# A change to a kernel

A Trainium2 kernel in raw Bass. Each change is traced through the code before it is run; then its result is given, and at the end why.

## The inputs

From the reference program:

~~~python
kernel_name = 'mk_gps_d1_gnn_r8_8b9cd9'
~~~

The reference program's inputs, by name, type and shape:

~~~text
x: float32 [6250, 512]
src: int32 [100000]
dst: int32 [100000]
L0_gnn_W_self: float32 [512, 512]
L0_gnn_W_neigh: float32 [512, 512]
L0_gnn_bias: float32 [512]
L0_gnn_gamma: float32 [512]
L0_gnn_beta: float32 [512]
L0_mix_w_qkv: float32 [1536, 512]
L0_mix_w_out: float32 [512, 512]
L0_mix_b_out: float32 [512]
L0_ffn_gate_w: float32 [8, 512]
L0_ffn_gate_b: float32 [8]
L0_ffn_sw1: float32 [2, 256, 512]
L0_ffn_sb1: float32 [2, 256]
L0_ffn_sw2: float32 [2, 512, 256]
L0_ffn_sb2: float32 [2, 512]
L0_ffn_rw1: float32 [8, 256, 512]
L0_ffn_rb1: float32 [8, 256]
L0_ffn_rw2: float32 [8, 512, 256]
L0_ffn_rb2: float32 [8, 512]
~~~

## The kernel

This version passes the check below. Parts that the changes do not touch are left out, as marked.

~~~python
from contextlib import ExitStack
import concourse.bass as bass
from concourse import mybir
ALU = mybir.AluOpType
ACT = mybir.ActivationFunctionType
AX_X = mybir.AxisListType.X
F32 = mybir.dt.float32
F16 = mybir.dt.float16
I32 = mybir.dt.int32
U32 = mybir.dt.uint32
RMAX = bass.bass_isa.ReduceOp.max
N, D = 6250, 512
E_EDGES = 100000
T = 125
NT = N // T
G = 2
NG = NT // G
GT = G * T
# ... lines 19 to 24 left out
NS = 2
FC = (NS + NE) * FE // 128
CH = 256
# ... lines 28 to 33 stand in the diff
EPS = 1e-5
XS = 2048.0
QS = 16384.0
KVQ, SN, W1, W2, GW, HB, MH = range(7)
PER2 = FC // KC
# ... lines 39 to 45 stand in the diff
    yd = nc.dram_tensor("yd", [MAXS * CH, D], F32).ap()
    with ExitStack() as ctx:
        def sb(name, shape, dt):
            return ctx.enter_context(nc.sbuf_tensor(name, shape, dt))
        names = """
# ... lines 51 to 56 left out
            k_ps k_neg v_ps k_exp k_relu v_sb kf ksum_add ctx_ps
            ksum_ps m_ps ctx_sb ksum_sb kinv_set beta_set mf_set mf_max mh_all mh_scale mh_hi mh_done
            xt_in xg_in q_ps q_neg q_exp q_relu q_phi q_u den_ps q_den q_rec q_hat q_hi q_lo
# ... lines 60 to 68 stand in the diff
            return [sem[name + "0"], sem[name + "1"]]
        Wsn = sb("Wsn", [128, 2, 8, D], F16)
        Wq = sb("Wq", [128, 2, KC, D], F16)
# ... lines 72 to 87 left out
        iota_i = sb("iota_i", [128, T], I32)
        iota_f = sb("iota_f", [128, T], F32)
        iota_e = sb("iota_e", [128, NE], F32)
        ebuf = [sb(f"ebuf{j}", [128, 2 * SLOTS], I32) for j in range(G)]
# ... lines 92 to 95 left out
        after = ohs[0:T, 0:2 * 3 * 2 * NT].bitcast(F32).rearrange("p (r n) -> p r n", r=3)
# ... lines 97 to 103 left out
        sv = sb("sv", [128, 8], F32)
        S_KV, S_Q, S_H, S_W1, S_W2, S_G, S_ATT = range(7)
        ksum = sb("ksum", [128, KC], F32)
        kinv = sb("kinv", [128, KC], F32)
        sched = sb("sched", [1, 2, 64], I32)
# ... lines 109 to 116 left out
        gi = sb("gi", [T, 2, 8], U32)
# ... lines 118 to 123 left out
        before = sb("before", [T, NE], F16)
        place = sb("place", [T, 2, NE], F32)
        placed = sb("placed", [T, 2, 2, NE], F32)
        posf = sb("posf", [T, 2, 2], F32)
        posi = sb("posi", [T, 2, 2], I32)
# ... lines 129 to 137 stand in the diff
        idx = sb("idx", [128, 2], I32)
        sched2 = sb("sched2", [T, 16], I32)
        RING = SLOTS * 2 * D // 2
        region1 = sb("region1", [128, RING], F32)
        ring = region1[:, :].bitcast(F16).rearrange("p (s n) -> p s n", s=SLOTS)
        at = [0]
        def carve(region, n, dt=F32, parts=128):
            words = n if dt == F32 else n // 2
            v = region[0:parts, at[0]:at[0] + words]
            at[0] += words
            assert at[0] <= region.shape[1]
            return v if dt == F32 else v.bitcast(dt)
        xa = [carve(region1, D, parts=T) for _ in range(2)]
        xn = [carve(region1, D, parts=T) for _ in range(2)]
        tab = [carve(region1, 2 * D, F16, T) for _ in range(2)]
        xT = carve(region1, 2 * KC * GT, F16).rearrange("p (s k n) -> p s k n", s=2, k=KC)
        ke = [carve(region1, D, parts=T) for _ in range(2)]
        kr = [carve(region1, D, parts=T) for _ in range(2)]
        kf = [carve(region1, D, parts=T) for _ in range(2)]
        vf = [carve(region1, D, parts=T) for _ in range(2)]
        kacc = carve(region1, D, parts=T)
        at[0] = 0
        tg = carve(region1, 2 * 2 * D, F16).rearrange("p (c n) -> p c n", c=2)
        tTc = carve(region1, 2 * KC * CH, F16).rearrange("p (s k n) -> p s k n", s=2, k=KC)
        gelc = carve(region1, 2 * CH).rearrange("p (c n) -> p c n", c=2)
# ... lines 163 to 168 stand in the diff
        WoutT = carve(region2, KC * D).rearrange("p (k n) -> p k n", k=KC)
        ctxT = carve(region2, KC * 128).rearrange("p (k n) -> p k n", k=KC)
        Mf = carve(region2, KC * D).rearrange("p (k n) -> p k n", k=KC)
        cnt = carve(region2, 64)
        thr = carve(region2, 64)
        row = carve(region2, 8 * 64, parts=1).rearrange("p (r n) -> p r n", r=8)
        tri = carve(region2, 128)
        d_f = carve(region2, EC)
        junk = carve(region2, EC)
        at[0] = 0
        d_i = carve(region2, EC).bitcast(I32)
        n_i = carve(region2, EC).bitcast(I32)
        at[0] = 0
        xg = carve(region2, G * D, parts=T).rearrange("p (j n) -> p j n", j=G)
        xTg = carve(region2, 2 * KC * GT, F16).rearrange("p (s k n) -> p s k n", s=2, k=KC)
        qe = carve(region2, KC * GT).rearrange("p (k n) -> p k n", k=KC)
        hh = carve(region2, G * D)
        qr = hh[:, 0:KC * GT].rearrange("p (k n) -> p k n", k=KC)
        hh = hh[0:T, :].rearrange("p (j n) -> p j n", j=G)
        qh = carve(region2, 2 * KC * GT, F16).rearrange("p (s k n) -> p s k n", s=2, k=KC)
        mean = carve(region2, G * D, parts=T).rearrange("p (j n) -> p j n", j=G)
# ... lines 190 to 204 stand in the diff
            return bank[b][:, 0:2 * GT].rearrange("p (c n) -> p c n", c=2)
        def four(b):
            return bank[b][:, 0:KC * T].rearrange("p (c n) -> p c n", c=KC)
        def parts16(b, n):
            return bank[b][:, :].bitcast(F16).rearrange("p (s k n) -> p s k n", s=2, k=KC)[:, :, :, 0:n]
        def both(j):
            return slice(j * T, (j + 1) * T)
# ... lines 212 to 219 left out
        waiting.append(region1[:, 3 * 2048:3 * 2048 + HID])
        wlist = [(w_kv, region1[:, 0:2 * 2048], Wkv.rearrange("p s k n -> p s (k n)"), KVQ, "kvq_in"),
                 (w_q, region1[:, 2 * 2048:3 * 2048], Wq[:].rearrange("p s k n -> p s (k n)"), KVQ, "kvq_in"),
                 (w_sn, region2[:, 4096:8192], Wsn[:].rearrange("p s k n -> p s (k n)"), SN, "sn_in")]
# ... lines 224 to 229 left out
        def three(ps, xh, xl, wh, wl, first, last):
            wmm(ps, xh, wh, start=first, stop=False)
            wmm(ps, xh, wl, start=False, stop=False)
            return wmm(ps, xl, wh, start=False, stop=last)
        def past(i):
            return not isinstance(i, int) or i > 0
# ... lines 236 to 239 left out
        def _(sp):
# ... lines 241 to 245 left out
            for r, t in enumerate((bias_bc, gamma_bc, beta_bc)):
                sp.dma_start(t[:], rows[r:r + 1, :].partition_broadcast(128)).then_inc(sem["rows_in"], 16)
# ... lines 248 to 253 left out
            sp.dma_start(Mf[0:T, 0, :], rows[3:4, :].partition_broadcast(T)).then_inc(sem["wout_in"], 16)
            def nodes(i):
                for j in range(G):
                    if past(i):
                        sp.wait_ge(sem["ln_out"], 2 * i + j - 1)
                    sp.dma_start(xa[j], x[bass.ds(i * GT + j * T, T), :]).then_inc(pair("x_in")[j], 16)
# ... lines 260 to 262 left out
            def edge_steps(g, j):
# ... lines 264 to 266 left out
                hi = sp.value_load(sched[0:1, 1, bass.ds(t + 1, 1)], min_val=1, max_val=4000)
                with sp.Fori(lo, hi) as r:
                    later = (r - lo + 63) // 64 & 1
                    halves, rows = sp.to_reg(r + 1), sp.to_reg(later * r + 1)
                    sp.wait_ge(sem["agg_half"], halves)
                    sp.wait_ge(sem["ring_in"], rows)
                    off = nc.s_assert_within((first + (r - lo) * SPAN) * 2, 0, 2 * E_EDGES,
                                              skip_runtime_bounds_check_because="a tile has edges / SPAN steps, rounded up")
                    sp.dma_start(ebuf[j][:], edges[bass.ds(off, 2 * SPAN)].rearrange("(p q) -> p q", p=128)).then_inc(sem["e_in"], 16)
            sp.wait_ge(sem["sched_set"], 1)
            edge_steps(0, 0)
            for j in range(G):
                sp.wait_ge(pair("tab_out")[j], 16 * NG)
            sp.wait_ge(sem["xt_out"], 16 * NG)
            sp.wait_ge(sem["m_ps"], KC)
            def load_xt(i):
                if past(i):
                    sp.wait_ge(sem["h_ps"], 2 * i)
                sp.dma_start(xTg.rearrange("p s k n -> p (s k n)"), xnt[bass.ds(i, 1), :, :].rearrange("a p n -> (a p) n")).then_inc(sem["xt_in"], 16)
            def load_x(i):
                if past(i):
                    sp.wait_ge(sem["h_res"], 2 * i)
# ... lines 289 to 295 stand in the diff
                sp.dma_start(table2[bass.ds(i * GT, GT), :].rearrange("(j p) n -> p j n", j=G), tab2).then_inc(sem["rows2_out"], 16)
                sp.wait_ge(sem["tt_sb"], 2 * i + 2)
                sp.dma_start(x2t[bass.ds(i, 1), :, :].rearrange("a p n -> (a p) n"), tT.rearrange("p s k n -> p (s k n)")).then_inc(sem["x2t_out"], 16)
            def group(i, prev, nxt):
# ... lines 300 to 304 left out
                    store_normalised(prev)
                if nxt is not None:
                    load_xt(nxt)
# ... lines 308 to 313 stand in the diff
            with sp.Fori(1, NG - 1) as i:
                group(i, i - 1, i + 1)
            group(NG - 1, NG - 2, None)
            store_normalised(NG - 1)
            sp.wait_ge(sem["agg_end"], NT)
            for e in range(NE):
                sp.dma_start(b2bc[:, e, :], b_2[e:e + 1, :].partition_broadcast(128)).then_inc(sem["b2_in"], 16)
            sp.wait_ge(sem["sched2_set"], 1)
            sp.wait_ge(sem["scat"], 64 * NG)
            for e in range(NE):
# ... lines 324 to 327 left out
                with sp.Fori(lo if e else 1, hi) as r:
# ... lines 329 to 331 left out
                    sp.dma_start(idx[:], slots[bass.ds(off, CH), :].rearrange("(p c) o -> p (c o)", p=128)).then_inc(sem["ix_in"], 16)
            sp.wait_ge(sem["x2_out"], 16 * NG)
            sp.wait_ge(sem["rows2_out"], 16 * NG)
            sp.wait_ge(sem["x2t_out"], 16 * NG)
            for k in range(NS):
                sp.dma_start(sb2[:, k, :], b_2[NE + k:NE + k + 1, :].partition_broadcast(T)).then_inc(sem["sb2_in"], 16)
            def load_turned(i, b, used=True):
# ... lines 339 to 368 stand in the diff
            pool.memset(blk[:], 0.0).then_inc(sem["ident_set"], 1)
            pool.wait_ge(sem["ident_set"], 2)
# ... lines 371 to 381 left out
            pool.iota(tok[:], [[T, 2]], base=-GT, channel_multiplier=1).then_inc(sem["ident_set"], 1)
            pool.wait_ge(sem["disp_set"], 1)
            pool.dma_start(slots.rearrange("(p c) o -> p (c o)", p=128), no_nodes).then_inc(sem["slots_out"], 16)
            pool.wait_ge(sem["mx_all"], 1)
            pool.partition_all_reduce(ma[:, 0:6], mg[:, 0:6], 128, RMAX).then_inc(sem["mx_all"], 1)
            def tabs(i):
# ... lines 388 to 390 left out
                for j in range(G):
                    pool.wait_ge(sem["xn_lo"], 2 * i + j + 1)
                    pool.dma_start(table[bass.ds(i * GT + j * T, T), :], tab[j]).then_inc(pair("tab_out")[j], 16)
# ... lines 394 to 398 left out
            def xt_store(i):
                for j in range(G):
                    pool.wait_ge(sem["xt_lo"], 2 * i + j + 1)
                pool.dma_start(xnt[bass.ds(i, 1), :, :].rearrange("a p n -> (a p) n"), xT.rearrange("p s k n -> p (s k n)")).then_inc(sem["xt_out"], 16)
            pool.wait_ge(sem["w_conv_hi"], NW + 1)
            pool.wait_ge(sem["w_conv_lo"], NW + 1)
            pool.dma_start(yd[MINS * CH:MAXS * CH, :].rearrange("(p r) (h n) -> p (r h) n", p=128, h=2),
                           no_nodes.bitcast(F32)[:, None, 0:D // 2].broadcast_to([128, (MAXS - MINS) * CH // 128 * 2, D // 2])).then_inc(sem["slots_out"], 16)
# ... lines 407 to 414 left out
            for j in range(G):
                pool.wait_ge(pair("tab_out")[j], 16 * NG)
# ... lines 417 to 419 left out
            def gathers(g, j):
# ... lines 421 to 423 left out
                with pool.Fori(lo, hi) as r:
# ... lines 425 to 428 left out
                    for s in range(SPLIT):
                        pool.indirect_dma_start(
                            out=ring[:, s, :], out_offset=None, in_=table,
                            in_offset=bass.IndirectOffsetOnAxis(ap=ebuf[j][:, 2 * s:2 * s + 1].bitcast(U32), axis=0),
# ... lines 433 to 435 left out
                    for s in range(SPLIT, SLOTS):
                        pool.indirect_dma_start(
                            out=ring[:, s, :], out_offset=None, in_=table,
                            in_offset=bass.IndirectOffsetOnAxis(ap=ebuf[j][:, 2 * s:2 * s + 1].bitcast(U32), axis=0),
                        ).then_inc(sem["gathered_b"], 16)
            def dispatch(i):
# ... lines 442 to 444 left out
                for j in range(G):
                    for k in range(2):
# ... lines 447 to 449 left out
                        ).then_inc(sem["scat"], 16)
            def residual(i):
                pool.wait_ge(sem["xg_in"], 16 * (i + 1))
                pool.tensor_tensor(xg, xg, beta_bc[0:T, None, :].broadcast_to([T, G, D]), ALU.add).then_inc(sem["xb"], 1)
# ... lines 454 to 458 left out
            pool.wait_ge(sem["slots_out"], 32)
# ... lines 460 to 475 left out
            pool.wait_ge(sem["agg_end"], NT)
            pool.wait_ge(sem["rows2_out"], 16 * NG)
            def rows_of(r):
# ... lines 479 to 482 left out
                for c in range(2):
                    pool.indirect_dma_start(
                        out=tg[:, c, :], out_offset=None, in_=table2,
                        in_offset=bass.IndirectOffsetOnAxis(ap=idx[:, c:c + 1].bitcast(U32), axis=0),
                    ).then_inc(sem["g_in"], 16)
            pool.wait_ge(sem["sched2_set"], 1)
# ... lines 489 to 491 left out
            with pool.Fori(1, total) as r:
# ... lines 493 to 497 left out
            all_out = pool.to_reg(total * 16 + 16)
            pool.wait_ge(sem["consts"], 1)
# ... lines 500 to 524 stand in the diff
            for n in order:
                _, held, dst, grp, _ = wlist[n]
                if n > FF:
# ... lines 528 to 531 left out
            def hi(i):
                for j in range(G):
                    act.wait_ge(sem["ln_out"], 2 * i + j + 1)
                    if past(i):
                        act.wait_ge(pair("tab_out")[j], 16 * i)
                    act.activation(tab[j][:, 0:D], xn[j], ACT.Copy).then_inc(sem["xn_hi"], 1)
            def features(i):
                for j in range(G):
# ... lines 540 to 542 left out
                    act.activation(kr[j], bank[2 + j][0:T, :], ACT.Relu, scale=sv[0:T, S_KV:S_KV + 1]).then_inc(sem["k_relu"], 1)
# ... lines 544 to 546 left out
                    act.activation(vf[j], bank[4 + j][0:T, :], ACT.Copy, scale=sv[0:T, S_KV:S_KV + 1]).then_inc(sem["v_sb"], 1)
            def hi_t(i):
                for j in range(G):
# ... lines 550 to 554 left out
                    act.activation(xT[:, 0, :, both(j)], four(j), ACT.Copy).then_inc(sem["xt_hi"], 1)
# ... lines 556 to 568 left out
            def split_normalised(i):
                for j in range(G):
                    act.wait_ge(sem["tn_sb"], 2 * i + j + 1)
                    if past(i):
                        act.wait_ge(sem["rows2_out"], 16 * i)
# ... lines 574 to 580 left out
                        act.wait_ge(sem["x2t_out"], 16 * i)
# ... lines 582 to 630 left out
            act.wait_ge(sem["sched2_set"], 1)
# ... lines 632 to 667 left out
                    act.wait_ge(sem["d_f1"], 2 * i + e + 1)
                    if past(i):
                        act.wait_ge(sem["d_lo"], 2 * i + e - 1)
# ... lines 671 to 673 left out
                                       scale=sv[:, S_W1:S_W1 + 1]).then_inc(sem["d_gelu"], 1)
                    act.wait_ge(sem["d_gelu"], 4 * i + 2 * e + 2)
                    if past(i):
                        act.wait_ge(sem["d_f2"], 2 * i)
                    act.activation(hTd[e][:, 0], geld[e], ACT.Copy, scale=sg[:, HB:HB + 1]).then_inc(sem["d_hi"], 1)
            act.wait_ge(sem["x2_out"], 16 * NG)
            act.wait_ge(sem["rows2_out"], 16 * NG)
            act.wait_ge(sem["x2t_out"], 16 * NG)
# ... lines 682 to 685 left out
        def _(pe):
# ... lines 687 to 693 left out
            def turn(i):
                for j in range(G):
# ... lines 696 to 698 left out
                    for k in range(KC):
                        last = pe.transpose(four(j)[:, k, :], xn[j][:, k * 128:(k + 1) * 128], ident[0:T, 0:T])
                    last.then_inc(sem["xt_ps"], 1)
            def keys_values(i):
                for j in range(G):
# ... lines 704 to 707 left out
                    for b, done, used in ((2, "k_ps", "k_relu"), (4, "v_ps", "v_sb")):
# ... lines 709 to 711 left out
                        for k in range(KC):
                            last = three(bank[b + j][0:T, :], xT[:, 0, k, both(j)], xT[:, 1, k, both(j)],
                                         Wkv[:, 0, k, w0:w0 + D], Wkv[:, 1, k, w0:w0 + D], k == 0, k == KC - 1)
                        last.then_inc(sem[done], 1)
            def context(i):
                for j in range(G):
                    pe.wait_ge(sem["kf"], 2 * i + j + 1)
                    pe.wait_ge(sem["v_sb"], 2 * i + j + 1)
                    for p in range(KC):
                        c = slice(128 * p, 128 * p + 128)
                        last = wmm(bank[6][:, c], vf[j][:, c], kf[j][:, c], start=False, stop=False, skip_group_check=True)
# ... lines 723 to 737 left out
            for p in range(KC):
                last = wmm(bank[7][:, p:p + 1], kacc[:, 128 * p:128 * p + 128], ones[0:T, :], start=(p == 0), stop=True, skip_group_check=True)
# ... lines 740 to 744 left out
            def aggregate(g, j):
# ... lines 746 to 752 left out
                with pe.Fori(lo, hi) as r:
# ... lines 754 to 756 left out
                    for s in range(SLOTS):
                        if s == SPLIT:
                            pe.wait_ge(sem["gathered_b"], (r + 1) * (16 * (SLOTS - SPLIT)))
                        for part in range(2):
                            last = wmm(bank[6][0:T, :], oh[:, s, :], ring[:, s, part * D:(part + 1) * D],
# ... lines 762 to 768 left out
            def turn_normalised(i):
                for j in range(G):
# ... lines 771 to 773 left out
                    for part in range(2):
                        for k in range(KC):
                            c = part * D + k * 128
                            last = pe.transpose(parts16(j, T)[:, part, k, :], tab2[:, j, c:c + 128], ident16[0:T, 0:T])
                    last.then_inc(sem["tt_ps"], 1)
            def gate(i):
                pe.wait_ge(sem["tt_sb"], 2 * i + 2)
                for j in range(G):
                    for k in range(KC):
                        last = three(bank[2][0:T, 8 * j:8 + 8 * j], tT[:, 0, k, both(j)], tT[:, 1, k, both(j)],
                                     Wg[:, 0, k, :], Wg[:, 1, k, :], k == 0, k == KC - 1)
                    last.then_inc(sem["gate_ps"], 1)
            def places(i):
                pe.wait_ge(sem["gate_dve"], GATE_STEPS * i + 9)
                for j in range(G):
# ... lines 789 to 792 left out
                    last = wmm(ps, ones16w[0:T, 0:T], before[:], start=False, stop=True)
                last.then_inc(sem["pos_ps"], 1)
            def group(i, prev, nxt):
# ... lines 796 to 798 left out
                for c in range(KC):
                    for k in range(KC):
# ... lines 801 to 804 left out
                        last = wmm(ps, Wq[:, 1, k, f], xTg[:, 0, k, :], start=False, stop=(k == KC - 1))
# ... lines 806 to 809 left out
                for j in range(G):
                    pe.wait_ge(sem["mean_sb"], 2 * i + j + 1)
                    for k in range(KC):
                        last = pe.transpose(four(2 + j)[:, k, :], mean[:, j, k * 128:(k + 1) * 128], ident[0:T, 0:T])
                    last.then_inc(sem["mt_ps"], 1)
                for j in range(G):
# ... lines 816 to 822 left out
                    for k in range(KC):
                        last = three(bank[4 + j][0:T, :], mT[:, 0, k, both(j)], mT[:, 1, k, both(j)],
                                     Wsn[:, 0, KC + k, :], Wsn[:, 1, KC + k, :], False, k == KC - 1)
                    last.then_inc(sem["h_ps"], 1)
                    if j == 0:
# ... lines 828 to 830 left out
                        for c in range(2):
                            pe.wait_ge(sem["q_u"], 4 * i + 2 * c + 2)
                            for k in range(2):
                                last = wmm(two(c)[:, k, :], blk[:], qe[:, 2 * c + k, :], start=True, stop=True)
# ... lines 835 to 843 left out
                for j in range(G):
                    for k in range(KC):
                        last = three(bank[j][0:T, :], qh[:, 0, k, both(j)], qh[:, 1, k, both(j)],
# ... lines 847 to 867 left out
            wmm(bank[2][0:T, 0:NE], ones16w[0:T, 0:T], before[:], start=True, stop=True).then_inc(sem["cnt_ps"], 1)
            pe.wait_ge(sem["sched2_set"], 1)
            def turn_rows(r):
# ... lines 871 to 874 left out
                for c in range(2):
                    for part in range(2):
                        for k in range(KC):
                            f = part * D + k * 128
                            last = pe.transpose(parts16(2 + c, 128)[:, part, k, :], tg[:, c, f:f + 128], ident16[:, :])
                    last.then_inc(sem["ct_ps"], 1)
            def hidden(e, r):
# ... lines 882 to 885 left out
                for c in range(2):
                    f = slice(256 * (NS + e) + 128 * c, 256 * (NS + e) + 128 * c + 128)
                    ps = bank[0][:, c * CH:(c + 1) * CH]
                    for k in range(KC):
                        wmm(ps, w1(0, k, f), tTc[:, 0, k, :], start=(k == 0), stop=False)
                        wmm(ps, w1(0, k, f), tTc[:, 1, k, :], start=False, stop=False)
                        last = wmm(ps, w1(1, k, f), tTc[:, 0, k, :], start=False, stop=(k == KC - 1))
                last.then_inc(sem["ch_ps"], 1)
            def project(e, n):
                pe.wait_ge(sem["c_hi"], n)
                pe.wait_ge(sem["c_lo"], n)
                for j in range(2):
                    pe.wait_ge(sem["y_sb"], 2 * n + j)
                    for c in range(2):
                        f = 2 * (NS + e) + c
                        m = slice(128 * j, 128 * j + 128)
                        last = three(bank[4 + j][:, :], hTc[:, 0, c, m], hTc[:, 1, c, m],
                                     w2(0, f), w2(1, f), c == 0, c == 1)
                    last.then_inc(sem["cp_ps"], 1)
            turn_rows(0)
            for e in range(NE):
# ... lines 907 to 912 left out
                with pe.Fori(lo + 1, hi) as r:
                    hidden(e, r)
                    turn_rows(r + 1)
                    project(e, r)
# ... lines 917 to 923 stand in the diff
                    f = slice(256 * e + 128 * c, 256 * e + 128 * c + 128)
                    ps = two(e)[:, c, :]
                    for k in range(KC):
                        wmm(ps, w1(0, k, f), tTd[b][:, 0, k, :], start=(k == 0), stop=False)
# ... lines 928 to 942 stand in the diff
            last_rows = pe.value_load(sched2[0:1, NE:NE + 1], min_val=2 * NE, max_val=400)
            pe.wait_ge(sem["ct_act"], last_rows + 1)
            pe.wait_ge(sem["ct_dve"], last_rows + 1)
# ... lines 946 to 966 stand in the diff
            dve.tensor_copy(iota_e[:], iota_f[:, 0:NE]).then_inc(sem["iota_set"], 1)
            dve.wait_ge(sem["iota_set"], 2)
            ts(eoff[:], iota_e[:], float(CAP), None, ALU.mult).then_inc(sem["disp_set"], 1)
            dve.wait_ge(sem["ident_set"], 9)
            dve.tensor_copy(ident16[:], ident[:]).then_inc(sem["disp_set"], 1)
            dve.tensor_copy(tri16[:], tri[:]).then_inc(sem["disp_set"], 1)
            ts(thr[:, 0:NT + 1], iota_f[:, 0:NT + 1], float(T), None, ALU.mult).then_inc(sem["iota_set"], 1)
# ... lines 974 to 978 left out
            tt(junk[0:EP, :], d_i[0:EP, :], n_i[0:EP, :], ALU.is_gt).then_inc(sem["edge_viol"], 1)
# ... lines 980 to 982 left out
            for n, (_, held, _, grp, loaded) in enumerate(wlist):
# ... lines 984 to 998 left out
            def scales(c0, c1, sm, n):
                ts(ma[:, c0:c1], ma[:, c0:c1], 2.0 ** -40, None, ALU.max).then_inc(sm, 1)
                dve.wait_ge(sm, n + 1)
                ts(mp[:, c0:c1].bitcast(I32), ma[:, c0:c1].bitcast(I32), 0x7F800000, None, ALU.bitwise_and).then_inc(sm, 1)
                dve.wait_ge(sm, n + 2)
                ts(sg[:, c0:c1].bitcast(I32), mp[:, c0:c1].bitcast(I32), -1.0, float((127 + 14 + 127) << 23), ALU.mult, ALU.add).then_inc(sm, 1)
                dve.wait_ge(sm, n + 3)
                ts(si[:, c0:c1].bitcast(I32), sg[:, c0:c1].bitcast(I32), -1.0, float(254 << 23), ALU.mult, ALU.add).then_inc(sm, 1)
                dve.wait_ge(sm, n + 4)
            stt(ma[:, HB:HB + 1], ma[:, W1:W1 + 1], 512.0, ma[:, HB:HB + 1], ALU.mult, ALU.add).then_inc(sem["mx_scale"], 1)
            dve.wait_ge(sem["mx_scale"], 1)
            scales(0, 6, sem["mx_scale"], 1)
            for col, grp, f in ((S_KV, KVQ, 1 / XS), (S_Q, KVQ, 1 / (8 * XS)), (S_H, SN, 1 / XS), (S_W1, W1, 1 / XS), (S_G, GW, 1 / XS)):
                ts(sv[:, col:col + 1], si[:, grp:grp + 1], f, None, ALU.mult).then_inc(sem["mx_scale"], 1)
            tt(sv[:, S_W2:S_W2 + 1], si[:, W2:W2 + 1], si[:, HB:HB + 1], ALU.mult).then_inc(sem["mx_scale"], 1)
            for step, n in enumerate(order):
                _, held, dst, grp, _ = wlist[n]
# ... lines 1016 to 1117 left out
            while d < NT + 1:
                dve.wait_ge(sem["edge_step"], n)
                dve.tensor_copy(b[:, 0:d], a[:, 0:d]).then_inc(sem["edge_step"], 1)
                tt(b[:, d:NT + 1], a[:, d:NT + 1], a[:, 0:NT + 1 - d], ALU.add).then_inc(sem["edge_step"], 1)
                a, b, d, n = b, a, 2 * d, n + 2
            dve.wait_ge(sem["edge_step"], n)
            dve.tensor_copy(sched[:, 1, 0:NT + 1], a[:, 0:NT + 1]).then_inc(sem["edge_step"], 1)
            dve.wait_ge(sem["edge_step"], n + 1)
            dve.tensor_copy(sched[:, 0, 0:NT], ST[:, 0:NT]).then_inc(sem["sched_set"], 1)
            def onehots(g, j):
# ... lines 1128 to 1133 left out
                with dve.Fori(lo, hi) as r:
                    dve.wait_ge(sem["e_in"], (r + 1) * 16)
                    dve.wait_ge(sem["agg_ps"], r + 1)
                    tt(oh, iota_f[:, None, :].broadcast_to([128, SLOTS, T]),
                       ebuf[j][:, 1:2 * SLOTS:2][:, :, None].broadcast_to([128, SLOTS, T]), ALU.is_equal).then_inc(sem["onehot"], 1)
# ... lines 1139 to 1147 left out
            tt(beta_bc[0:T, :], beta_bc[0:T, :], Mf[0:T, 0, :], ALU.add).then_inc(sem["beta_set"], 1)
# ... lines 1149 to 1160 left out
            dve.wait_ge(sem["disp_set"], 4)
            dve.wait_ge(sem["slots_out"], 32)
# ... lines 1163 to 1165 left out
            scales(MH, MH + 1, sem["mh_scale"], 0)
            ts(sv[:, S_ATT:S_ATT + 1], si[:, MH:MH + 1], 1 / QS, None, ALU.mult).then_inc(sem["mh_scale"], 1)
            dve.wait_ge(sem["mh_hi"], 1)
# ... lines 1169 to 1174 stand in the diff
                dve.wait_ge(sem["deg_step"], 4 * g + 2 * j + 1)
                dve.reciprocal(dg[:, j, 1:2], dg[:, j, 0:1]).then_inc(sem["deg_step"], 1)
                dve.wait_ge(sem["deg_step"], 4 * g + 2 * j + 2)
# ... lines 1178 to 1180 left out
            def split_normalised(i):
                for j in range(G):
                    dve.wait_ge(sem["tn_hi"], 2 * i + j + 1)
                    tt(tab2[:, j, D:2 * D], tn[:, j, :], tab2[:, j, 0:D], ALU.subtract).then_inc(sem["tn_lo"], 1)
            def gate(i):
                done, base = sem["gate_dve"], GATE_STEPS * i
                dve.wait_ge(sem["gate_ps"], 2 * i + 2)
                stt(gl[:], bank[2][0:T, 0:16].rearrange("p (j e) -> p j e", j=G), sv[0:T, S_G:S_G + 1],
                    gateb_bc[0:T, None, :].broadcast_to([T, G, NE]), ALU.mult, ALU.add).then_inc(done, 1)
# ... lines 1190 to 1203 left out
                tt(choice[:], iota_e[0:T, None, None, :].broadcast_to([T, G, 2, NE]),
                   gif[:, :, :, None].broadcast_to([T, G, 2, NE]), ALU.is_equal).then_inc(done, 1)
                dve.wait_ge(done, base + 8)
                tt(chosen[:], choice[:, :, 0, :], choice[:, :, 1, :], ALU.add).then_inc(done, 1)
# ... lines 1208 to 1210 left out
                tt(wk[:, bass.ds(2 * i, 2), :], ew[:], gs[:, :, 2:3].broadcast_to([T, G, 2]), ALU.mult).then_inc(done, 1)
            def places(i):
                done, base = sem["gate_dve"], GATE_STEPS * i
                dve.wait_ge(sem["pos_ps"], i + 1)
                tt(place[:], bank[3][0:T, 0:16].rearrange("p (j e) -> p j e", j=G),
                   eoff[0:T, None, :].broadcast_to([T, G, NE]), ALU.add).then_inc(done, 1)
                dve.wait_ge(done, base + 12)
                tt(placed[:], choice[:], place[:, :, None, :].broadcast_to([T, G, 2, NE]), ALU.mult).then_inc(done, 1)
# ... lines 1219 to 1221 left out
                if past(i):
                    dve.wait_ge(sem["scat"], 64 * i)
# ... lines 1224 to 1281 left out
                        dve.wait_ge(sem["x2_out"], 16 * i)
# ... lines 1283 to 1306 left out
            stepped = sem["cnt_step"]
            dve.wait_ge(sem["agg_end"], NT)
            dve.wait_ge(sem["cnt_ps"], 1)
# ... lines 1310 to 1321 left out
            for e in range(1, NE):
# ... lines 1323 to 1325 left out
                tt(P2, P2, P1, ALU.add).then_inc(stepped, 1)
                n += 2
            a, b, d = KA, KB, 1
            while d < NE + 1:
                dve.wait_ge(stepped, n)
                dve.tensor_copy(b[:, 0:d], a[:, 0:d]).then_inc(stepped, 1)
                tt(b[:, d:NE + 1], a[:, d:NE + 1], a[:, 0:NE + 1 - d], ALU.add).then_inc(stepped, 1)
                a, b, d, n = b, a, 2 * d, n + 2
            dve.wait_ge(stepped, n)
            dve.tensor_copy(pos[:].rearrange("p t k -> p (t k)"), P2).then_inc(sem["yd_pos"], 1)
            dve.tensor_copy(sched2[:, 0:NE + 1], a[:, 0:NE + 1]).then_inc(sem["sched2_set"], 1)
            dve.wait_ge(sem["agg_end"], NT)
            dve.wait_ge(sem["b2_in"], 16 * NE)
            dve.wait_ge(sem["sched2_set"], 1)
# ... lines 1340 to 1344 left out
            def made(e, n):
                for j in range(2):
                    dve.wait_ge(sem["cp_ps"], 2 * n + j)
                    dve.wait_ge(sem["y_st"], n * 16)
                    stt(ysb[:, j, :], bank[4 + j][:, :], sv[:, S_W2:S_W2 + 1], b2bc[:, e, :], ALU.mult, ALU.add).then_inc(sem["y_sb"], 1)
            def low(r):
                dve.wait_ge(sem["c_hi"], r + 1)
                stt(hTc[:, 1], gelc, sg[:, HB:HB + 1], hTc[:, 0], ALU.mult, ALU.subtract).then_inc(sem["c_lo"], 1)
            turned_rows(0)
            for e in range(NE):
# ... lines 1355 to 1360 left out
                with dve.Fori(lo + 1, hi) as r:
                    turned_rows(r + 1)
                    made(e, r)
                    low(r)
            made(NE - 1, hi)
# ... lines 1366 to 1393 stand in the diff
    import numpy as np
    import concourse.bacc as bacc
# ... lines 1396 to 1401 left out
    dst = np.concatenate([a["dst"], np.full(SPAN, N, np.int32)]).astype(np.int32)
# ... lines 1403 to 1429 left out
~~~

## The check

Each version is built for the chip and then run in the instruction-level simulator with its race detector on. The run must end, and the outputs must be finite and agree with the reference within bounds. A version can fail by a data race, a semaphore race, a deadlock, NaN or inf, wrong values, a read of memory that it has not written, or a refusal by the build. The simulator fills memory that was never written with NaN and refuses most reads of bytes that still belong to an earlier tile.

## Change 1, to the kernel above

~~~diff
--- before.py
+++ after.py
@@ -28,6 +28,7 @@
 CAP = -(-N // CH) * CH
 MINS = -(-2 * N // CH)
 MAXS = 2 * N // CH + 2 * NE
+T16 = T // 16 * 16
 SPLIT = 9
 NEWTON = 3
 HID = (NS + NE) * FE
@@ -39,7 +40,7 @@
 def gps_layer_kernel(nc, x, edges, dst_flat, w_kv, w_q, w_sn, w_out, w_gate, w_1, w_2, b_1, b_2, rows, gate_b, out):
     table = nc.dram_tensor("table", [N, 2 * D], F16).ap()
     xnt = nc.dram_tensor("xnt", [NG, 128, 2 * KC * GT], F16).ap()
-    x2d = nc.dram_tensor("x2d", [N, D], F32).ap()
+    x2d = nc.dram_tensor("x2d", [NG, 128, G * D], F32).ap()
     table2 = nc.dram_tensor("table2", [N, 2 * D], F16).ap()
     x2t = nc.dram_tensor("x2t", [NG, 128, 2 * KC * GT], F16).ap()
     slots = nc.dram_tensor("slots", [NE * CAP, 1], I32).ap()
@@ -60,9 +61,9 @@
             e_in gathered_a gathered_b onehot onehot_cnt deg_step ring_in agg_half agg_ps agg_end mean_sb
             mt_ps mt_hi mt_lo h_ps h_sb h_step h_gam h_res xb att_ps x2_sb z_step
             tn_sb tn_hi tn_lo tt_ps tt_sb gate_ps gate_dve gate_exp pos_ps
-            rows2_out x2t_out x2_out scat slots_out disp_set yd_pos cnt_ps cnt_step sched2_set
+            rows2_out x2t_out x2_out scat slots_out disp_set yd_pos pos_set x2_pad cnt_ps cnt_step sched2_set
             b2_in ix_in g_in ct_ps ct_act ct_dve ch_ps c_gelu c_hi c_lo cp_ps y_sb y_st
-            sb2_in sb2_sum dt_in0 dt_in1 dx_in yi_set yg_in d_f1 d_gelu d_hi d_lo d_f2 d_y d_res d_out
+            sb2_in sb2_sum dt_in0 dt_in1 dx_in0 dx_in1 yi_set yg_in0 yg_in1 d_f1 d_gelu d_hi d_lo d_f2 d_y d_res d_out0 d_out1
         """.split()
         sem = {n: ctx.enter_context(nc.semaphore(n)) for n in names}
         def pair(name):
@@ -129,9 +130,10 @@
         tok = sb("tok", [T, 2], I32)
         eoff = sb("eoff", [128, NE], F32)
         wk = sb("wk", [T, NT, 2], F32)
-        pos = sb("pos", [T, NT, 2], I32)
-        yi = sb("yi", [T, 4], I32)
-        wcur = sb("wcur", [T, 4], F32)
+        pos_all = sb("pos_all", [128, NT, 2], I32)
+        pos = pos_all[0:T]
+        yi = [sb(f"yi{b}", [128, 4], I32) for b in range(2)]
+        wcur = [sb(f"wcur{b}", [T, 4], F32) for b in range(2)]
         tri16 = sb("tri16", [128, 128], F16)
         ident16 = sb("ident16", [128, 128], F16)
         ones16w = sb("ones16w", [128, 128], F16)
@@ -163,6 +165,9 @@
         hTc = carve(region1, 2 * 2 * CH, F16).rearrange("p (s c n) -> p s c n", s=2, c=2)
         ysb = carve(region1, 2 * D).rearrange("p (c n) -> p c n", c=2)
         b2bc = carve(region1, NE * D).rearrange("p (e n) -> p e n", e=NE)
+        at[0] = 0
+        yr = [carve(region1, G * 2 * D).rearrange("p (j k n) -> p j k n", j=G, k=2) for _ in range(2)]
+        res = [carve(region1, G * D).rearrange("p (j n) -> p j n", j=G) for _ in range(2)]
         region2 = sb("region2", [128, 11168], F32)
         at[0] = 0
         Wkv = carve(region2, 2 * KC * 2 * D, F16).rearrange("p (s k n) -> p s k n", s=2, k=KC)
@@ -190,15 +195,14 @@
         tn = carve(region2, G * D, parts=T).rearrange("p (j n) -> p j n", j=G)
         tab2 = carve(region2, 2 * G * D, F16, T).rearrange("p (j n) -> p j n", j=G)
         tT = carve(region2, 2 * KC * GT, F16).rearrange("p (s k n) -> p s k n", s=2, k=KC)
-        x2 = carve(region2, G * D, parts=T).rearrange("p (j n) -> p j n", j=G)
+        x2_all = carve(region2, G * D).rearrange("p (j n) -> p j n", j=G)
+        x2 = x2_all[0:T]
         mT = carve(region2, 2 * KC * GT, F16).rearrange("p (s k n) -> p s k n", s=2, k=KC)
         at[0] = 0
         tTd = [carve(region2, 2 * KC * GT, F16).rearrange("p (s k n) -> p s k n", s=2, k=KC) for _ in range(2)]
         geld = [carve(region2, 2 * GT).rearrange("p (c n) -> p c n", c=2) for _ in range(NS)]
         hTd = [carve(region2, 2 * 2 * GT, F16).rearrange("p (s c n) -> p s c n", s=2, c=2) for _ in range(NS)]
-        acc = carve(region2, G * D, parts=T).rearrange("p (j n) -> p j n", j=G)
-        yr = carve(region2, G * 2 * D, parts=T).rearrange("p (j k n) -> p j k n", j=G, k=2)
-        res = carve(region2, G * D, parts=T).rearrange("p (j n) -> p j n", j=G)
+        acc = [carve(region2, G * D).rearrange("p (j n) -> p j n", j=G) for _ in range(2)]
         sb2 = carve(region2, 2 * D, parts=T).rearrange("p (j n) -> p j n", j=2)
         bank = [ctx.enter_context(nc.psum_tensor(f"bank{b}", [128, 512], F32)) for b in range(8)]
         def two(b):
@@ -289,7 +293,7 @@
                 sp.dma_start(xg, x[bass.ds(i * GT, GT), :].rearrange("(j p) n -> p j n", j=G)).then_inc(sem["xg_in"], 16)
             def store_x2(i):
                 sp.wait_ge(sem["x2_sb"], 2 * i + 2)
-                sp.dma_start(x2d[bass.ds(i * GT, GT), :].rearrange("(j p) n -> p j n", j=G), x2).then_inc(sem["x2_out"], 16)
+                sp.dma_start(x2d[bass.ds(i, 1), :, :].rearrange("a p n -> (a p) n"), x2_all.rearrange("p j n -> p (j n)")).then_inc(sem["x2_out"], 16)
             def store_normalised(i):
                 sp.wait_ge(sem["tn_hi"], 2 * i + 2)
                 sp.wait_ge(sem["tn_lo"], 2 * i + 2)
@@ -308,6 +312,7 @@
                     load_x(nxt)
                 store_x2(i)
             edge_steps(0, 1)
+            sp.wait_ge(sem["x2_pad"], 1)
             load_xt(0)
             load_x(0)
             group(0, None, 1)
@@ -339,30 +344,30 @@
                 if used:
                     sp.wait_ge(sem["d_f1"], 2 * i - 2)
                 sp.dma_start(tTd[b].rearrange("p s k n -> p (s k n)"), x2t[bass.ds(i, 1), :, :].rearrange("a p n -> (a p) n")).then_inc(pair("dt_in")[b], 16)
-            def loads(i):
-                if past(i):
-                    sp.wait_ge(sem["d_res"], 2 * i)
-                sp.dma_start(acc, x2d[bass.ds(i * GT, GT), :].rearrange("(j p) n -> p j n", j=G)).then_inc(sem["dx_in"], 16)
-            def store(i):
+            def load_x2(i, b, used=True):
+                if used:
+                    sp.wait_ge(sem["d_res"], 2 * i - 2)
+                sp.dma_start(acc[b].rearrange("p j n -> p (j n)"), x2d[bass.ds(i, 1), :, :].rearrange("a p n -> (a p) n")).then_inc(pair("dx_in")[b], 16)
+            def store(i, b):
                 sp.wait_ge(sem["d_res"], 2 * i + 2)
-                sp.dma_start(out[bass.ds(i * GT, GT), :].rearrange("(j p) n -> p j n", j=G), res).then_inc(sem["d_out"], 16)
-            load_turned(0, 0, False)
-            loads(0)
-            load_turned(1, 1, False)
+                rows = out[bass.ds(i * GT, GT), :].rearrange("(j p) n -> p j n", j=G)
+                sp.dma_start(rows[0:T16], res[b][0:T16]).then_inc(pair("d_out")[b], 16)
+                sp.dma_start(rows[T16:T], res[b][T16:T]).then_inc(pair("d_out")[b], 16)
+            for b in range(2):
+                load_turned(b, b, False)
+                load_x2(b, b, False)
             with sp.Fori(0, (NG - 3) // 2) as m:
-                load_turned(2 * m + 2, 0)
-                loads(2 * m + 1)
-                store(2 * m)
-                load_turned(2 * m + 3, 1)
-                loads(2 * m + 2)
-                store(2 * m + 1)
+                for b in range(2):
+                    store(2 * m + b, b)
+                    load_x2(2 * m + b + 2, b)
+                    load_turned(2 * m + b + 2, b)
+            store(NG - 3, 0)
+            load_x2(NG - 1, 0)
             load_turned(NG - 1, 0)
-            loads(NG - 2)
-            store(NG - 3)
-            loads(NG - 1)
-            store(NG - 2)
-            store(NG - 1)
-            sp.wait_ge(sem["d_out"], 16 * NG)
+            store(NG - 2, 1)
+            store(NG - 1, 0)
+            sp.wait_ge(sem["d_out0"], 32 * (NG // 2 + 1))
+            sp.wait_ge(sem["d_out1"], 32 * (NG // 2))
         @block.gpsimd
         def _(pool):
             pool.memset(ident[:], 0.0).then_inc(sem["ident_set"], 1)
@@ -500,25 +505,28 @@
             pool.wait_ge(sem["y_st"], all_out)
             pool.wait_ge(sem["x2_out"], 16 * NG)
             pool.wait_ge(sem["x2t_out"], 16 * NG)
-            def chosen_rows(i):
-                if past(i):
-                    pool.wait_ge(sem["yg_in"], 64 * i)
-                    pool.wait_ge(sem["d_y"], 4 * i)
-                pool.tensor_copy(yi[:], pos[:, bass.ds(2 * i, 2), :].rearrange("p j k -> p (j k)")).then_inc(sem["yi_set"], 1)
-                pool.tensor_copy(wcur[:], wk[:, bass.ds(2 * i, 2), :].rearrange("p j k -> p (j k)")).then_inc(sem["yi_set"], 1)
+            def chosen_rows(i, b, used=True):
+                if used:
+                    pool.wait_ge(sem["d_y"], 4 * i - 4)
+                pool.tensor_copy(yi[b][:], pos_all[:, bass.ds(2 * i, 2), :].rearrange("p j k -> p (j k)")).then_inc(sem["yi_set"], 1)
+                pool.tensor_copy(wcur[b][:], wk[:, bass.ds(2 * i, 2), :].rearrange("p j k -> p (j k)")).then_inc(sem["yi_set"], 1)
                 slots_in = of(pool, 2 * i + 2)
                 pool.wait_ge(sem["consts"], 1)
                 pool.wait_ge(sem["yi_set"], slots_in)
                 for j in range(G):
                     for k in range(2):
                         pool.indirect_dma_start(
-                            out=yr[:, j, k, :], out_offset=None, in_=yd,
-                            in_offset=bass.IndirectOffsetOnAxis(ap=yi[:, 2 * j + k:2 * j + k + 1].bitcast(U32), axis=0),
-                        ).then_inc(sem["yg_in"], 16)
+                            out=yr[b][:, j, k, :], out_offset=None, in_=yd,
+                            in_offset=bass.IndirectOffsetOnAxis(ap=yi[b][:, 2 * j + k:2 * j + k + 1].bitcast(U32), axis=0),
+                        ).then_inc(pair("yg_in")[b], 16)
+            pool.wait_ge(sem["pos_set"], 1)
             pool.wait_ge(sem["yd_pos"], 1)
-            chosen_rows(0)
-            with pool.Fori(1, NG) as i:
-                chosen_rows(i)
+            chosen_rows(0, 0, False)
+            chosen_rows(1, 1, False)
+            with pool.Fori(1, NG // 2) as m:
+                for b in range(2):
+                    chosen_rows(2 * m + b, b)
+            chosen_rows(NG - 1, 0)
         @block.scalar
         def _(act):
             act.wait_ge(sem["mx_scale"], 5)
@@ -917,7 +925,7 @@
             project(NE - 1, hi)
             def hidden_shared(i, b, e):
                 if e == 0:
-                    pe.wait_ge(pair("dt_in")[b], 8 * (i + 2) if b == 0 else 8 * (i + 1))
+                    pe.wait_ge(pair("dt_in")[b], 8 * (i - b) + 16)
                 if past(i):
                     pe.wait_ge(sem["d_gelu"], 4 * i - 2 + 2 * e)
                 for c in range(2):
@@ -928,15 +936,15 @@
                         wmm(ps, w1(0, k, f), tTd[b][:, 1, k, :], start=False, stop=False)
                         last = wmm(ps, w1(1, k, f), tTd[b][:, 0, k, :], start=False, stop=(k == KC - 1))
                 last.then_inc(sem["d_f1"], 1)
-            def project_shared(i, e):
+            def project_shared(i, b, e):
                 pe.wait_ge(sem["d_hi"], 2 * i + e + 1)
                 pe.wait_ge(sem["d_lo"], 2 * i + e + 1)
                 for j in range(G):
                     if past(i) and e == 0:
-                        pe.wait_ge(sem["d_res"], 2 * i + j - 1)
+                        pe.wait_ge(sem["d_res"], 2 * i - 2)
                     for c in range(2):
                         f = 2 * e + c
-                        last = three(bank[2 + j][0:T, :], hTd[e][:, 0, c, both(j)], hTd[e][:, 1, c, both(j)],
+                        last = three(bank[2 + 2 * b + j][0:T, :], hTd[e][:, 0, c, both(j)], hTd[e][:, 1, c, both(j)],
                                      w2(0, f), w2(1, f), f == 0, f == 2 * NS - 1)
                     if e == NS - 1:
                         last.then_inc(sem["d_f2"], 1)
@@ -946,21 +954,31 @@
             pe.wait_ge(sem["c_gelu"], 2 * last_rows)
             hidden_shared(0, 0, 0)
             hidden_shared(0, 0, 1)
-            project_shared(0, 0)
-            with pe.Fori(0, (NG - 1) // 2) as m:
-                for b in (1, 0):
-                    i = 2 * m + 2 - b
+            project_shared(0, 0, 0)
+            hidden_shared(1, 1, 0)
+            project_shared(0, 0, 1)
+            hidden_shared(1, 1, 1)
+            project_shared(1, 1, 0)
+            with pe.Fori(1, NG // 2) as m:
+                for b in range(2):
+                    i = 2 * m + b
                     hidden_shared(i, b, 0)
-                    project_shared(i - 1, 1)
+                    project_shared(i - 1, 1 - b, 1)
                     hidden_shared(i, b, 1)
-                    project_shared(i, 0)
-            project_shared(NG - 1, 1)
+                    project_shared(i, b, 0)
+            hidden_shared(NG - 1, 0, 0)
+            project_shared(NG - 2, 1, 1)
+            hidden_shared(NG - 1, 0, 1)
+            project_shared(NG - 1, 0, 0)
+            project_shared(NG - 1, 0, 1)
         @block.vector
         def _(dve):
             tt, ts, stt = dve.tensor_tensor, dve.tensor_scalar, dve.scalar_tensor_tensor
             for t, v in ((ones, 1.0), (ones16, 1.0), (half, -0.5), (tiny, 1e-8), (zeros16, 0.0), (ones16w, 1.0), (mx, 0.0), (before, 0.0)):
                 dve.memset(t[:], v).then_inc(sem["consts"], 1)
             dve.memset(no_nodes, 0).then_inc(sem["disp_set"], 1)
+            dve.memset(pos_all[:], 0).then_inc(sem["pos_set"], 1)
+            dve.wait_ge(sem["pos_set"], 1)
             dve.wait_ge(sem["ident_set"], 6)
             dve.tensor_copy(iota_f[:], iota_i[:]).then_inc(sem["iota_set"], 1)
             dve.wait_ge(sem["iota_set"], 1)
@@ -1169,6 +1187,8 @@
             stt(Mh[:, 1].rearrange("p k n -> p (k n)"), Mf.rearrange("p k n -> p (k n)"), sg[:, MH:MH + 1],
                 Mh[:, 0].rearrange("p k n -> p (k n)"), ALU.mult, ALU.subtract).then_inc(sem["mh_done"], 1)
             dve.wait_ge(sem["mh_done"], 1)
+            dve.memset(x2_all[96:128], 0.0).then_inc(sem["x2_pad"], 1)
+            dve.wait_ge(sem["x2_pad"], 1)
             def means(g, j):
                 dve.wait_ge(sem["agg_end"], 2 * g + j + 1)
                 ts(dg[:, j, 0:1], bank[7][0:T, 0:1], 1.0, None, ALU.max).then_inc(sem["deg_step"], 1)
@@ -1366,28 +1386,32 @@
             dve.wait_ge(sem["sb2_in"], 32)
             tt(sb2[:, 0, :], sb2[:, 0, :], sb2[:, 1, :], ALU.add).then_inc(sem["sb2_sum"], 1)
             dve.wait_ge(sem["sb2_sum"], 1)
-            def combine(i):
+            def combine(i, b):
                 for e in range(NS):
                     dve.wait_ge(sem["d_hi"], 2 * i + e + 1)
                     stt(hTd[e][:, 1], geld[e], sg[:, HB:HB + 1], hTd[e][:, 0], ALU.mult, ALU.subtract).then_inc(sem["d_lo"], 1)
-                dve.wait_ge(sem["dx_in"], 16 * (i + 1))
-                tt(acc, acc, sb2[:, 0:1, :].broadcast_to([T, G, D]), ALU.add).then_inc(sem["sb2_sum"], 1)
-                dve.wait_ge(sem["yg_in"], 64 * (i + 1))
+                x2b = acc[b][0:T]
+                dve.wait_ge(pair("dx_in")[b], 8 * (i - b) + 16)
+                tt(x2b, x2b, sb2[:, 0:1, :].broadcast_to([T, G, D]), ALU.add).then_inc(sem["sb2_sum"], 1)
+                dve.wait_ge(pair("yg_in")[b], 32 * (i - b) + 64)
                 dve.wait_ge(sem["sb2_sum"], i + 2)
                 for k in range(2):
                     for j in range(G):
                         if k:
                             dve.wait_ge(sem["d_y"], 4 * i + j + 1)
-                        stt(acc[:, j, :], yr[:, j, k, :], wcur[:, 2 * j + k:2 * j + k + 1], acc[:, j, :], ALU.mult, ALU.add).then_inc(sem["d_y"], 1)
+                        stt(x2b[:, j, :], yr[b][0:T, j, k, :], wcur[b][:, 2 * j + k:2 * j + k + 1], x2b[:, j, :], ALU.mult, ALU.add).then_inc(sem["d_y"], 1)
                 for j in range(G):
                     dve.wait_ge(sem["d_y"], 4 * i + 3 + j)
                     dve.wait_ge(sem["d_f2"], 2 * i + j + 1)
-                    if past(i):
-                        dve.wait_ge(sem["d_out"], 16 * i)
-                    stt(res[:, j, :], bank[2 + j][0:T, :], sv[0:T, S_W2:S_W2 + 1], acc[:, j, :], ALU.mult, ALU.add).then_inc(sem["d_res"], 1)
-            combine(0)
-            with dve.Fori(1, NG) as i:
-                combine(i)
+                    if past(i - b):
+                        dve.wait_ge(pair("d_out")[b], 16 * (i - b))
+                    stt(res[b][0:T, j, :], bank[2 + 2 * b + j][0:T, :], sv[0:T, S_W2:S_W2 + 1], x2b[:, j, :], ALU.mult, ALU.add).then_inc(sem["d_res"], 1)
+            combine(0, 0)
+            combine(1, 1)
+            with dve.Fori(1, NG // 2) as m:
+                for b in range(2):
+                    combine(2 * m + b, b)
+            combine(NG - 1, 0)
 GATE_STEPS = 19
 NORM_STEPS = 6 + 3 * NEWTON
 def kernel(**inputs):
~~~

### Trace

1. The diff in order.
   - New `T16 = 112`. `x2d` becomes `[NG, 128, G*D]`.
   - Semaphores: `pos_set` and `x2_pad` are new; `dx_in`, `yg_in` and `d_out` become pairs.
   - `pos_all` has 128 rows; `yi` and `wcur` are doubled.
   - `yr` and `res` move to region1 and are doubled. `acc` is doubled in region2. `x2_all` has 128 rows.
   - SP: `store_x2`, a wait on `x2_pad`, `load_x2`, `store`, and new loops.
   - Pool: `chosen_rows` with two buffers.
   - PE: `dt_in` formula, banks `2 + 2*b + j`, new loop.
   - DVE: memsets of `pos_all` and `x2_all[96:128]`, and a new `combine`.

2. Layout of region2 (words).
   - Group phase: xg 0–1024, xTg –2024, qe –3024, hh –4048, qh –5048, mean –6072, tn –7096, tab2 –8120, tT –9120, x2_all –10144, mT –11144. This is within 11168.
   - Shared phase: tTd –2000, geld –3000, hTd –4000, acc –6048, sb2 –7072. The sb2 load now lands on mean and tn. SP waits `x2_out`, `rows2_out` and `x2t_out` at 16*NG first; `rows2_out` follows `tn_hi` and `tn_lo`, and `x2_out` follows the last use of mean. That closes it.

3. Rows 125–127 of `x2_all`: who writes them? `dve.memset(x2_all[96:128], 0.0)` does, 32 partitions from 96, and x2 then overwrites 96–124. DVE waits `x2_pad` at once, and SP waits it before the group loop.
   - Earlier tenants of columns 9120–10144 are row (partition 0), tri and d_f. These belong to the setup, which precedes `sched_set` and `mh_done` on DVE.
   - Could SP's wait deadlock? The waits printed on DVE before the memset are `disp_set`, `slots_out` and the mh chain, none of which needs `load_xt(0)`. Closed on the printed lines.

4. `pos_all` is zeroed on DVE with a wait on `pos_set`, and rows 0–124 are rewritten under `yd_pos`. Pool waits both, then copies 128 rows to `yi[b]`. Pad index 0 reads yd row 0, which is stored in the first expert step, and Pool has waited `y_st >= all_out`. Nothing here is unwritten.

5. SP loop, NG = 25: `range(0, 11)`.
   - m=0: store 0, load 2, store 1, load 3. m=10: store 20, load 22, store 21, load 23. Tail: store 22, load 24, store 23, store 24. All 25 groups are loaded and stored once.
   - `load_x2(i)` waits `d_res >= 2i-2`, which is the end of group i-2, the last user of `acc[b]`. `load_turned(i)` waits `d_f1 >= 2i-2`, likewise.
   - Arrivals: `8*(i-b)+16` gives 16 for i=0 and 1, 32 for 2 and 3, and 208 = 13*16 for 24. Right. The next load on that semaphore is issued only after DVE (or PE) has passed the wait, so no two DMAs blur one count.

6. `d_out`: two DMAs, 112 and 13 rows, add 32 a group. DVE waits `16*(i-b)`: 32 at i=2 and 3, 352 at 23, 384 = 12*32 at 24. The final waits are 416 and 384, for 13 even and 12 odd groups. `store(i)` is issued only after `d_res` of i, so the sum is always a full one.

7. Pool: `chosen_rows` for 0, 1, then m=1..11 giving 2–23, then 24. It waits `d_y >= 4i-4`, the four products of i-2, which frees `yr[b]`, `wcur[b]` and, through `yg_in`, `yi[b]`. DVE waits `32*(i-b)+64`: 64, 64, 128, 128, …, 832 = 13*64. `yi_set >= 2i+2` covers both copies, so `wcur` is ordered through the gather.

8. PE: order hs(0,0), hs(0,1), ps(0,0), hs(1,0), ps(0,1), hs(1,1), ps(1,0); then i=2..23; then the tail for 24. Each e is projected once per group.
   - Banks 2,3 serve even groups and 4,5 odd ones; `d_res >= 2i-2` is the read of i-2. At i=1 the wait is for 0, which is trivially met.
   - Banks 4 and 5 held expert sums read by `made`. Does anything order the first shared write after that read? `project_shared(1, 1, 0)` waits `d_lo >= 3`, which DVE raises in `combine(1, 1)`, behind `made(NE - 1, hi)` in its strict FIFO. Closed.

9. Deadlock walk.
   - `combine(0)` needs `d_f2` from ps(0,1), behind hs(1,0), which needs `dt_in1` 16 (loaded up front) and `d_gelu` 2. Then ps(1,0) needs `d_lo` 3, after `combine(0)` ends. No cycle.
   - Late: hs(24,0) needs load 24, behind `d_res` 46, that is `combine(22)`; that needs ps(22,1), behind hs(23,0), whose load waited only `d_res` 44. It proceeds.

10. Aliases in region1. `yr[0]` 0–2048 covers tg and tTc; `yr[1]` 2048–4096 covers gelc, hTc and ysb; res 4096–6144 covers b2bc.
    - Pool's gather starts after every `y_st`. The last store follows `y_sb`, `cp_ps`, and the last `project`, which waits `c_hi` and `c_lo`; gelc, hTc and ysb are finished.
    - PE's extra `turn_rows(r + 1)` reads tg before that last project, and the skill's TensorE page says matmuls complete in program order. DVE's `turned_rows(r + 1)` stands before `made`.
    - b2bc is read by DVE and res is written later by DVE, behind DVE's `d_y` waits, which count products issued after `made`.

11. One writer of tTc is left: ACT's copy of the extra turn (`ct_act`). PE waits `ct_act >= last_rows + 1`; Pool does not in its printed lines. If ACT issues that copy before the `c_hi` activation of the same trip, the last project and hence `y_st` follow it. If after, `yr[0]` could meet it unordered. ACT's loop is in left-out lines, so this stays open; DVE's mirror has the turn first.

12. Space and legality: the sizes of `yi` and `wcur` grow by 32 bytes a partition in all, and region1 already holds b2bc to 8192 words. Five more semaphores join a list partly left out. All new DVE operands start at partition 0 or 96; the DMA at row 112 is free of engine start limits.

13. The riskiest access is the gather into `yr[0]` over tg and tTc. `pool.wait_ge(sem["y_st"], all_out)` orders it after every printed user; ACT's last tTc copy rests on unseen order. Counts, buffers and banks agree everywhere else, so the forecast is a pass, with a data race as the alternative.

Verdict before the run: it passes the check (chance of passing: 73 in 100).

### Result

The version passed the check. It also gave the right result on a Trainium2 chip.

## Why change 1 passed

A near version read memory that it had not written, or went out of bounds:

~~~text
RuntimeError: Attempt to read data for sbuf tensor region2 (id: 75) accessed memory that's partially uninitialized
~~~

From that version to this one:

~~~diff
--- before.py
+++ after.py
@@ -62,5 +62,5 @@
             mt_ps mt_hi mt_lo h_ps h_sb h_step h_gam h_res xb att_ps x2_sb z_step
             tn_sb tn_hi tn_lo tt_ps tt_sb gate_ps gate_dve gate_exp pos_ps
-            rows2_out x2t_out x2_out scat slots_out disp_set yd_pos pos_set cnt_ps cnt_step sched2_set
+            rows2_out x2t_out x2_out scat slots_out disp_set yd_pos pos_set x2_pad cnt_ps cnt_step sched2_set
             b2_in ix_in g_in ct_ps ct_act ct_dve ch_ps c_gelu c_hi c_lo cp_ps y_sb y_st
             sb2_in sb2_sum dt_in0 dt_in1 dx_in0 dx_in1 yi_set yg_in0 yg_in1 d_f1 d_gelu d_hi d_lo d_f2 d_y d_res d_out0 d_out1
@@ -313,4 +313,5 @@
                 store_x2(i)
             edge_steps(0, 1)
+            sp.wait_ge(sem["x2_pad"], 1)
             load_xt(0)
             load_x(0)
@@ -1187,4 +1188,6 @@
                 Mh[:, 0].rearrange("p k n -> p (k n)"), ALU.mult, ALU.subtract).then_inc(sem["mh_done"], 1)
             dve.wait_ge(sem["mh_done"], 1)
+            dve.memset(x2_all[96:128], 0.0).then_inc(sem["x2_pad"], 1)
+            dve.wait_ge(sem["x2_pad"], 1)
             def means(g, j):
                 dve.wait_ge(sem["agg_end"], 2 * g + j + 1)
~~~

The easiest place to break is the new whole-tile store. `store_x2` now sends all 128 partitions of `x2_all`, but x2 is `x2_all[0:T]` with T = 125, so no x2 write reaches rows 125 to 127. In columns 9120 to 10144 of region2, earlier tenants such as `row` (partition 0 alone, so none of those rows) and `tri` (128 words wide) cover them only in part.

`dve.memset(x2_all[96:128], 0.0).then_inc(sem["x2_pad"], 1)` supplies the missing bytes. It starts at partition 96 and also covers rows 96 to 124, so it must precede the x2 results. DVE waits for `x2_pad` at once. SP waits for `x2_pad` before `load_xt(0)`, and so before the first store. mT starts at word 10144, so no later group-phase carve overwrites the pad.

The near version differs only by the semaphore name, the SP wait, the memset and its DVE wait. Its message, a read of region2 that is "partially uninitialized", names no instruction; the reader is the `store_x2` DMA, the only printed read of `x2_all` past row 124. The rule comes from the check: a version can fail by a read of memory that it has not written.

The other 128-row read, of `pos_all`, is covered by `dve.memset(pos_all[:], 0)` and Pool's `pos_set` wait.

The trace in hindsight. Step 3 decided it: it asked who writes rows 125 to 127 and found the memset and both waits. No step's conclusion is proven false, but step 3's list of the waits printed on DVE before the memset is short: waits on `ident_set`, `iota_set`, `mx_scale` and `edge_step` are printed there too.

Step 3's list of earlier tenants includes d_f, whose end, word 9472 + EC, depends on a left-out constant. That does not affect the finding, since the memset covers the pad whatever lay there. Step 3's no-deadlock answer and step 4's claim that yd row 0 is stored also rested partly on left-out lines; the passing run bears both out.

Step 11 left ACT's last tTc copy against the gather into `yr[0]` open. The race detector reported nothing there, which settles it for the simulator. The chip's right result agrees but does not prove the order. The recounted totals 208, 832, 416 and 384 hold.

To carry over. When a DMA is widened from T rows to all 128 partitions, find the write that fills the extra rows. Check that it precedes both the real data sharing its partitions and the first DMA that reads them.
